# A change to a kernel

A Trainium2 kernel in raw Bass for eight cores. Each change is traced through the code before it is run; then its result is given, and at the end why.

## The inputs

From the reference program:

~~~python
kernel_name = 'mk_macaron_d2_jaxref_r8_1ef8f4'
~~~

The reference program's inputs, by name, type and shape, before any split over the cores:

~~~text
L0_attn_x: float32 [16, 512, 128]
L0_attn_in_proj_w: float32 [384, 128]
L0_attn_in_proj_b: float32 [384]
L0_attn_out_proj_w: float32 [128, 128]
L0_attn_out_proj_b: float32 [128]
L0_ffn_Wq: float32 [128, 128]
L0_ffn_Wk: float32 [128, 128]
L0_ffn_Wv: float32 [128, 128]
L0_ffn_Wo: float32 [128, 128]
L0_ffn_Wff: float32 [128, 128]
L1_attn_ln1_w: float32 [128]
L1_attn_ln1_b: float32 [128]
L1_attn_wq: float32 [128, 128]
L1_attn_bq: float32 [128]
L1_attn_wk: float32 [128, 128]
L1_attn_bk: float32 [128]
L1_attn_wv: float32 [128, 128]
L1_attn_bv: float32 [128]
L1_attn_wo: float32 [128, 128]
L1_attn_bo: float32 [128]
L1_attn_ln2_w: float32 [128]
L1_attn_ln2_b: float32 [128]
L1_attn_fc_w: float32 [128, 512]
L1_attn_fc_b: float32 [512]
L1_attn_proj_w: float32 [512, 128]
L1_attn_proj_b: float32 [128]
L1_ffn_w_gate: float32 [352, 128]
L1_ffn_w_up: float32 [352, 128]
L1_ffn_w_down: float32 [128, 352]
~~~

## The kernel

This version passes the check below. Parts that the changes do not touch are left out, as marked.

~~~python
from contextlib import ExitStack
import numpy as np
import concourse.bass as bass
from concourse import mybir
from concourse.alu_op_type import AluOpType as ALU
ACT = mybir.ActivationFunctionType
AX = mybir.AxisListType
F32 = mybir.dt.float32
BF16 = mybir.dt.bfloat16
U32 = mybir.dt.uint32
CORES = 8
P = 128
BATCHES, SEQ, D = 16, 512, 128
NB = BATCHES // CORES
NT = SEQ // P
H, DH = 16, 8
HG = 4
NG = H // HG
EW = DH + 1
VW = 32
PARTS = 3
# ... lines 22 to 25 left out
EPS_DEN = 1e-6
# ... lines 27 to 32 left out
MLP = 512
FF = 352
# ... lines 35 to 102 left out
STAGE1_PE = """
# ... lines 104 to 123 left out
    f_av:2.6 f_xT:3 f_av:2.7 f_scores:2.38 f_q:3 f_k:3 f_scores:2.39 f_v:3 f_scores:2.40-45 f_av:2.8-9
    f_scores:2.46-54 f_av:2.10 f_scores:2.55-56 f_av:2.11 f_scores:2.57-62 f_av:2.12 f_scores:2.63 f_av:2.13
    f_scores:3.0-6 f_av:2.14 f_scores:3.7-8 f_av:2.15 f_scores:3.9-12 wo:2 f_scores:3.13-14 f_av:3.0 zT:2
    f_scores:3.15-17 f_av:3.1 ff:2 f_scores:3.18-20 f_av:3.2-3 f_scores:3.21-30 f_av:3.4-5 f_scores:3.31-38 f_av:3.6
# ... lines 128 to 176 stand in the diff
        name, at = text.split(":")
        n, _, indices = at.partition(".")
        first, _, last = indices.partition("-")
# ... lines 180 to 183 left out
    for step in steps(STAGE1_PE):
        if step[0] in RING_STEPS:
            banks[step] = len(banks) % RING
    return banks
def macaron(nc,
# ... lines 189 to 193 left out
    with ExitStack() as ctx:
        x = ctx.enter_context(nc.sbuf_tensor("x", [P, NB * NT * D], F32))
        ident = ctx.enter_context(nc.sbuf_tensor("ident", [P, P], F32))
        neg_half = ctx.enter_context(nc.sbuf_tensor("neg_half", [P, NT], F32))
# ... lines 198 to 200 left out
        x_loaded = [ctx.enter_context(nc.semaphore(f"x_loaded{i}")) for i in range(NB)]
        ident_done, consts = (ctx.enter_context(nc.semaphore(name)) for name in ("ident_done", "consts"))
        with nc.Block() as block:
# ... lines 204 to 209 left out
            def _(pool):
                pool.memset(ident[:, :], 0.0).then_inc(consts, 1)
# ... lines 212 to 237 left out
def attention_layers(nc, env, qx, ffn_weights, attn_weights, fp4_weights, wT, wdT, x_loaded):
    x, ident, neg_half, ident_done, consts, used = env
    wq_in, wk_in, wv_in, wo_in, wff_in = ffn_weights
    inw, inb, outw, outb = attn_weights
    with ExitStack() as ctx:
        def sb(name, shape, dt=F32):
            return ctx.enter_context(nc.sbuf_tensor(name, shape, dt))
        def sem(name):
            used.append(ctx.enter_context(nc.semaphore(name)))
            return used[-1]
# ... lines 248 to 250 left out
        def bank(step, n, i=0):
# ... lines 252 to 266 left out
        stats_done, bn_done, vare_done, rstd_done, xn_done, xT_pe, xT_done = (
            sem(name) for name in ("stats_done", "bn_done", "vare_done", "rstd_done", "xn_done", "xT_pe", "xT_done"))
        proj_pe = {w: sem(f"proj_pe_{w}") for w in "qkv"}
        part1, part2, part3, rest_done, spilled = (
            {w: sem(f"{name}_{w}") for w in "qk"} for name in ("part1", "part2", "part3", "rest_done", "spilled"))
# ... lines 272 to 282 left out
        f_loaded, f_wo_loaded, f_permuted, vs_zeroed = (
            sem(name) for name in ("f_loaded", "f_wo_loaded", "f_permuted", "vs_zeroed"))
        f_v_done, f_sc_pe, f_max_done, f_exp_done = (
            sem(f"f_{name}") for name in ("v_done", "sc_pe", "max_done", "exp_done"))
        f_inv_done, f_vs_done, f_av_pe, f_u_done = (
            sem(f"f_{name}") for name in ("inv_done", "vs_done", "av_pe", "u_done"))
        f_wo_pe, f_zT_pe, f_zT_done, f_ff_pe = (sem(f"f_{name}") for name in ("wo_pe", "zT_pe", "zT_done", "ff_pe"))
        f_z_done, f_ssq_done, f_ssq_bounded, f_rn_done = (
            [sem(f"f_{name}{i}") for i in range(2)] for name in ("z_done", "ssq_done", "ssq_bounded", "rn_done"))
        f_gelu_done, f_x_updated = sem("f_gelu_done"), sem("f_x_updated")
# ... lines 293 to 305 left out
        a_loaded, a_turned_pe, masks_done, a_wt_done, va_ones, minus_done, minus_rows = (
            sem(name) for name in ("a_loaded", "a_turned_pe", "masks_done", "a_wt_done", "va_ones",
                                   "minus_done", "minus_rows"))
        a_v_done, a_max_pe, a_max_done = sem("a_v_done"), sem("a_max_pe"), sem("a_max_done")
        padded = sem("padded")
        a_mp1, a_mp2, a_mp3, a_mp4 = (sem(f"a_{name}") for name in ("mpart1", "mrest_done", "mpart2", "mpart3"))
        a_mT_pe, a_mT_done = sem("a_mT_pe"), sem("a_mT_done")
        a_mrow = [sem(f"a_mrow{g}") for g in range(NG)]
        a_sc_pe, a_exp_done, a_causal_done, a_av_pe, a_u_done = (
            sem(f"a_{name}") for name in ("sc_pe", "exp_done", "causal_done", "av_pe", "u_done"))
        a_uT_pe, a_rden_done, a_cx_done = sem("a_uT_pe"), sem("a_rden_done"), sem("a_cx_done")
        a_cT_pe, a_cT_done, a_wo_pe = sem("a_cT_pe"), sem("a_cT_done"), sem("a_wo_pe")
        a_biased_done, a_x_updated = sem("a_biased_done"), sem("a_x_updated")
        stacked = [[sem(f"stacked{i}_{c}") for c in range(len(STACK_HEADS))] for i in range(NB)]
# ... lines 320 to 330 left out
        def _(sp):
# ... lines 332 to 345 left out
            def rows_of_minus_one():
                sp.wait_ge(minus_done, 1)
                sp.wait_ge(padded, 2 * NB)
                for t in ks:
                    sp.dma_start(t[MROW:P, :, :], minus[:, :].unsqueeze(1).broadcast_to([PARTS, H, SEQ])).then_inc(minus_rows, 16)
# ... lines 351 to 494 left out
        def _(act):
            act.wait_ge(consts, CONSTS)
            act.activation(warm[:, :], neg_half[:, :], ACT.Exp)
            def f_exps(n, r):
# ... lines 499 to 502 left out
                act.activation(pt[q % NBUF][:, j, i * SEQ:(i + 1) * SEQ], bank("f_scores", n, r), ACT.Exp,
                               bias=f_negmax[:, r % 16:r % 16 + 1],
# ... lines 505 to 545 left out
            def a_first_part(n, w):
# ... lines 547 to 550 left out
                act.activation(parts[w][:, 0, :], bank(f"a_{w}", n), ACT.Identity,
                               bias=(a_bq if w == "q" else a_bk)[:, 0:1]).then_inc(part1[w], 1)
# ... lines 553 to 613 left out
        def _(dve):
# ... lines 615 to 681 left out
                dve.tensor_copy(f_z[:, :, :], bank("wo", n).rearrange("p (t d) -> p t d", d=D)).then_inc(f_z_done[0], 1)
# ... lines 683 to 694 left out
            def q_stats():
# ... lines 696 to 807 left out
        def _(pe):
            pe.wait_ge(ident_done, 1)
            freed = {}
            def take(step, n, i, semaphore, value):
                at = banks[step, n, i]
                if at in freed:
                    pe.wait_ge(*freed[at])
                freed[at] = (semaphore, value)
                return ps_ring[:, at, :]
            def turn(dst, src, done):
                for t in range(NT):
                    last = pe.transpose(dst[:, t * P:(t + 1) * P], src(t), ident[:, :])
                last.then_inc(done, 1)
# ... lines 821 to 1008 left out
def fp4_weight_buffers(ctx, nc, used, space):
    def sb(name, shape):
        return ctx.enter_context(nc.sbuf_tensor(f"w4_{name}", shape, F32))
# ... lines 1012 to 1019 left out
def w4_load(queue, w4, w_gate, w_up, w_down):
    raw, loaded = w4["raw"], w4["loaded"]
    queue.wait_ge(w4["zeroed"], 1)
    for m, w in enumerate((w_gate, w_up)):
# ... lines 1024 to 1026 left out
        queue.dma_start(raw[0:LAST, base + (CH - 1) * D:base + CH * D], w[(CH - 1) * P:FF, :]).then_inc(loaded, 16)
    queue.dma_start(raw[:, DOWN:COLS], w_down).then_inc(loaded, 16)
def w4_quantise(dve, w4):
    raw, y, magic, amax, scale, inv, chain = (
# ... lines 1031 to 1036 left out
    dve.tensor_reduce(amax[:, :, 0], blocks(raw), AX.X, ALU.max, apply_absolute_value=True).then_inc(chain, 1)
    dve.wait_ge(chain, 1)
    dve.tensor_scalar(scale[:, :, :], amax[:, :, :], 1.0 / FP4_MAX, SCALE_MIN, ALU.mult, ALU.max).then_inc(chain, 1)
    dve.wait_ge(chain, 2)
    dve.tensor_scalar(inv[:, :, :], amax[:, :, :], TIE_DOWN / FP4_MAX, TIE_DOWN * SCALE_MIN,
                      ALU.mult, ALU.max).then_inc(chain, 1)
    dve.wait_ge(chain, 3)
    dve.reciprocal(inv[:, :, :], inv[:, :, :]).then_inc(chain, 1)
    dve.wait_ge(chain, 4)
    dve.tensor_tensor(blocks(y), blocks(raw), over(inv), ALU.mult).then_inc(chain, 1)
# ... lines 1047 to 1050 left out
    dve.tensor_scalar(magic[:, :], magic[:, :], 1.0, MAGIC, ALU.max, ALU.mult).then_inc(chain, 1)
    dve.wait_ge(chain, 7)
    dve.tensor_tensor(y[:, :], y[:, :], magic[:, :], ALU.add).then_inc(chain, 1)
    dve.wait_ge(chain, 8)
    dve.tensor_tensor(y[:, :], y[:, :], magic[:, :], ALU.subtract).then_inc(chain, 1)
    dve.wait_ge(chain, 9)
    dve.tensor_tensor(blocks(y), blocks(y), over(scale), ALU.mult).then_inc(chain, 1)
# ... lines 1058 to 1068 left out
def w4_copy(dve, w4, banks, wT, wdT):
    copied = w4["copied"]
    dve.wait_ge(w4["turned"], 3)
    for m in range(2):
        dve.tensor_copy(wT[:, m * FF:(m + 1) * FF], banks[m][:, 0:FF]).then_inc(copied, 1)
# ... lines 1074 to 1080 left out
    for name, shape in (("bnst", [P, NT, 6]), ("mv", [P, NT, 2]), ("vare", [P, NT]), ("rstd", [P, NT]),
                        ("amax", [P, XB, 1]), ("scale", [P, XB, 1]), ("over", [P, XB, 1]), ("inv", [P, XB, 1]),
                        ("T0", [P, SEQ])):
# ... lines 1084 to 1092 left out
def x_stats(dve, qx, n):
# ... lines 1094 to 1101 left out
    dve.tensor_scalar(qx["vare"][:, :], qx["mv"][:, :, 1], EPS_LN, None, ALU.add).then_inc(qx["vare_done"], 1)
# ... lines 1103 to 1107 left out
def x_normalise(dve, qx, n):
# ... lines 1109 to 1111 left out
    for t in range(NT):
        dve.tensor_scalar(qx["xn"][:, t * D:(t + 1) * D], qx["x"][:, batch_cols(n, t)], qx["mv"][:, t, 0:1],
                          qx["rstd"][:, t:t + 1], ALU.subtract, ALU.mult).then_inc(qx["xn_done"], 1)
def x_scales(dve, qx, n, i):
# ... lines 1116 to 1121 left out
    if i == 1:
        dve.wait_ge(qx["amax_done"], n + 1)
        dve.tensor_scalar(qx["over"][:, :, :], qx["amax"][:, :, :], TIE_DOWN / FP4_MAX, TIE_DOWN * SCALE_MIN,
                          ALU.mult, ALU.max).then_inc(qx["over_done"], 1)
    if i == 2:
        dve.wait_ge(qx["over_done"], n + 1)
        dve.reciprocal(qx["inv"][:, :, :], qx["over"][:, :, :]).then_inc(qx["inv_done"], 1)
def x_divide(pool, qx, n):
# ... lines 1130 to 1132 left out
    pool.tensor_scalar(qx["scale"][:, :, :], qx["amax"][:, :, :], 1.0 / FP4_MAX, SCALE_MIN,
                       ALU.mult, ALU.max).then_inc(qx["scale_done"], 1)
    pool.wait_ge(qx["inv_done"], n + 1)
    pool.tensor_tensor(x_blocks(qx["y"]), x_blocks(qx["xn"]), x_over(qx["inv"]), ALU.mult).then_inc(qx["divided"], 1)
def x_round(dve, qx, n, i):
# ... lines 1138 to 1142 left out
    if i == 1:
        dve.wait_ge(qx["exponent"], n + 1)
        dve.tensor_scalar(m[:, :], m[:, :], 1.0, MAGIC, ALU.max, ALU.mult).then_inc(qx["magic"], 1)
    if i == 2:
        dve.wait_ge(qx["magic"], n + 1)
        dve.tensor_tensor(y[:, :], y[:, :], m[:, :], ALU.add).then_inc(qx["shifted"], 1)
# ... lines 1149 to 1151 left out
def x_rescale(pool, qx, n):
# ... lines 1153 to 1156 left out
    pool.tensor_tensor(x_blocks(qx["q"]), x_blocks(qx["y"]), x_over(qx["scale"]), ALU.mult).then_inc(qx["quantised"], 1)
def fp4_and_linear_layers(nc, env, qx, wT, wdT, out, stored, l_weights):
    x, ident, neg_half, ident_done, consts, used = env
    (ln1_w, ln1_b, wq_in, bq_in, wk_in, bk_in, wv_in, bv_in, wo_in, bo_in, ln2_w, ln2_b, fc_w, fc_b, proj_w,
     proj_b) = l_weights
    with ExitStack() as ctx:
        def sb(name, shape, dt=F32):
            return ctx.enter_context(nc.sbuf_tensor(f"s2_{name}", shape, dt))
        def sem(name):
            used.append(ctx.enter_context(nc.semaphore(f"s2_{name}")))
            return used[-1]
        def ps(name):
            return ctx.enter_context(nc.psum_tensor(f"s2_{name}", [P, SEQ], F32))
# ... lines 1170 to 1175 stand in the diff
        qx["T1"] = sb("x_T1", [P, SEQ])
        silu = [sb(f"silu{i}", [P, FF]) for i in range(2)]
        h, hy, hm, hq = ([sb(f"{name}{i}", [P, FF]) for i in range(NT)] for name in ("h", "hy", "hm", "hq"))
        h_amax, h_scale, h_over, h_inv = (
            [sb(f"{name}{i}", [P, HB, 1]) for i in range(NT)] for name in ("h_amax", "h_scale", "h_over", "h_inv"))
        hqT = [sb(f"hqT{i}", [P, CH * P]) for i in range(2)]
        minus_magic_done = sem("minus_magic_done")
        h_amax_done, h_scale_done, h_over_done, h_inv_done = (
            sem(name) for name in ("h_amax_done", "h_scale_done", "h_over_done", "h_inv_done"))
        h_divided, h_exponent, h_magic, h_shifted, h_rounded, h_quantised = (
            sem(name) for name in ("h_divided", "h_exponent", "h_magic", "h_shifted", "h_rounded", "h_quantised"))
        gateup_pe, silu_done, h_done = sem("gateup_pe"), sem("silu_done"), sem("h_done")
        hT_pe, hT_done, down_pe, q_x_updated = sem("hT_pe"), sem("hT_done"), sem("down_pe"), sem("q_x_updated")
        wraw, wqkv = sb("wraw", [P, 3, D]), sb("wqkv", [P, 3, D])
        wo, wfc, wproj = sb("wo", [P, D]), sb("wfc", [P, MLP]), sb("wproj", [P, MCH, D])
# ... lines 1191 to 1193 left out
        bias, ones = sb("bias", [PARTS, BIASES * D], BF16), sb("ones", [PARTS, P], BF16)
        l_bnst = [sb(f"l_bnst{i}", [P, NT, 6]) for i in range(3)]
        l_mv = [sb(f"l_mv{i}", [P, NT, 2]) for i in range(3)]
        l_vare, l_rstd, l_shift = ([sb(f"l_{name}{i}", [P, NT]) for i in range(3)] for name in ("vare", "rstd", "shift"))
        normed = sb("normed", [P, NB * NT * D])
        z, z2 = sb("z", [P, NT * D]), sb("z2", [P, NT * D])
# ... lines 1200 to 1211 stand in the diff
            sem(name) for name in ("loaded", "cols_loaded", "permuted", "ones_done", "split_done", "bias_done"))
        l_stats_done, l_bn_done, l_vare_done, l_rstd_done, l_shift_done, applied = (
            [sem(f"l_{name}{i}") for i in range(3)]
# ... lines 1215 to 1224 stand in the diff
        def over(small, count):
            return small.broadcast_to([P, count, QB])
        def blocks(t):
            return t[:, :].rearrange("p (b q) -> p b q", q=QB)
        def multiply1(eng, n, t):
# ... lines 1230 to 1246 stand in the diff
            for i, w in enumerate((wq_in, wk_in, wv_in)):
                sp.dma_start(wraw[:, i, :], w).then_inc(loaded, 16)
            with nc.allow_non_contiguous_dma(reason="a bias by dim, then head"):
# ... lines 1250 to 1259 left out
            sp.dma_start(wo[:, :], wo_in).then_inc(cols_loaded, 16)
# ... lines 1261 to 1263 left out
            for i in range(BIASES):
                sp.dma_start(bias[:, i * D:(i + 1) * D], bparts[i:i + 1, :, :]).then_inc(bias_done, 16)
            for i in range(NB):
                sp.wait_ge(q_x_updated, NB + i + 1)
                sp.dma_start(out[i].rearrange("(t p) d -> p t d", p=P),
                             x[:, cols(i, 0, NT)].rearrange("p (t d) -> p t d", d=D)).then_inc(stored, 16)
            sp.wait_ge(stored, 16 * NB)
        @block.gpsimd
# ... lines 1272 to 1279 stand in the diff
                if n >= 1:
                    pool.wait_ge(h_quantised, j + 1 - NT)
                pool.tensor_scalar(h_scale[t][:, :, :], h_amax[t][:, :, :], 1.0 / FP4_MAX, SCALE_MIN,
                                   ALU.mult, ALU.max).then_inc(h_scale_done, 1)
                pool.wait_ge(h_inv_done, j + 1)
                pool.tensor_tensor(blocks(hy[t]), blocks(h[t]), over(h_inv[t][:, :, :], HB),
                                   ALU.mult).then_inc(h_divided, 1)
            def scale_h(n, t):
# ... lines 1288 to 1292 left out
                pool.tensor_tensor(blocks(hq[t]), blocks(hy[t]), over(h_scale[t][:, :, :], HB),
                                   ALU.mult).then_inc(h_quantised, 1)
# ... lines 1295 to 1297 left out
                    pool.wait_ge(applied[i], NT * n)
                pool.tensor_tensor(l_rstd[i][:, :], l_vare[i][:, :], neg_half[:, :], ALU.pow).then_inc(l_rstd_done[i], 1)
            def features(n, t):
# ... lines 1301 to 1320 stand in the diff
                    pool.wait_ge(l_x_updated, n)
                pool.tensor_tensor(x_plus[:, :], x[:, cols(n, 0, NT)], x1[n][:, :], ALU.add).then_inc(x_plus_done, 1)
            pool.wait_ge(consts, CONSTS)
            for step, n, t in steps(STAGE2_POOL):
                if step == "q_scale":
                    x_rstd(pool, qx, n)
                if step == "divide_x":
                    x_divide(pool, qx, n)
                if step == "scale_x":
                    x_rescale(pool, qx, n)
                if step == "divide_h":
                    divide_h(n, t)
                if step == "scale_h":
                    scale_h(n, t)
                if step == "l_scale":
                    l_ln_scale(n, t)
                if step == "features":
                    features(n, t)
                if step == "mult1":
# ... lines 1340 to 1349 stand in the diff
        def _(act):
            act.wait_ge(minus_magic_done, 1)
            def q_turned_x(n):
# ... lines 1353 to 1355 left out
                act.activation(qx[f"T{n % 2}"][:, :], ps_turn[:, :], ACT.Copy).then_inc(qx["T_done"], 1)
            def q_silu(n, t):
                j = NT * n + t
# ... lines 1359 to 1365 stand in the diff
                               scale=MAGIC).then_inc(h_magic, 1)
            def q_turned_h(n, t):
                j = NT * n + t
# ... lines 1369 to 1371 left out
                act.activation(hqT[t % 2][:, 0:(CH - 1) * P], ps_hT[:, 0:(CH - 1) * P], ACT.Copy)
                act.activation(hqT[t % 2][0:LAST, (CH - 1) * P:CH * P],
                               ps_hT[0:LAST, (CH - 1) * P:CH * P], ACT.Copy).then_inc(hT_done, 1)
# ... lines 1375 to 1385 left out
            def l_turned_z(n):
# ... lines 1387 to 1391 left out
                act.activation(xnT[:, :], ps_turn[:, :], ACT.Identity, bias=ln_col[:, 1:2],
                               scale=ln_col[:, 0:1]).then_inc(zT_done, 1)
            def l_project(n, t):
                act.wait_ge(qkv_pe, NT * n + t + 1)
                if n >= 1:
                    act.wait_ge(f_done, NT * (n - 1) + t + 1)
# ... lines 1398 to 1412 stand in the diff
                    act.wait_ge(fc_pe, MCH * n)
                act.activation(z2T[:, :], ps_turn[:, :], ACT.Identity, bias=ln_col[:, 3:4],
                               scale=ln_col[:, 2:3]).then_inc(z2T_done, 1)
            def l_gelu(n, c):
# ... lines 1417 to 1419 left out
                act.activation(gT[:, c, :], ps_pair[c % 2][:, :], ACT.Gelu, bias=fcb[:, c:c + 1]).then_inc(gelu_done, 1)
            for step, n, t in steps(STAGE2_ACT):
                if step == "q_xT":
# ... lines 1423 to 1444 left out
        def _(dve):
            def stats(n, bnst, mv, vare, src, stats_done, bn_done, vare_done, free, count):
                if count > 0:
                    dve.wait_ge(free, count)
# ... lines 1449 to 1454 left out
                dve.tensor_scalar(vare[:, :], mv[:, :, 1], EPS_LN, None, ALU.add).then_inc(vare_done, 1)
            def l_stats(n, i, src):
                stats(n, l_bnst[i], l_mv[i], l_vare[i], src, l_stats_done[i], l_bn_done[i], l_vare_done[i],
                      applied[i], NT * n)
            def q_stats(n):
                if n >= NB:
                    dve.wait_ge(l_x_updated, n - NB + 1)
                x_stats(dve, qx, n)
            def stats_of_x(n):
                dve.wait_ge(q_x_updated, n + 1)
                l_stats(n, 0, lambda t: x[:, cols(n, t)])
            def stats_of_normed(n):
                dve.wait_ge(applied[0], NT * (n + 1))
                l_stats(n, 1, lambda t: normed[:, cols(n, t)])
            def h_multiply(n, t):
                j = NT * n + t
# ... lines 1471 to 1477 stand in the diff
                if n >= 1:
                    dve.wait_ge(h_scale_done, j + 1 - NT)
                dve.tensor_reduce(h_amax[t][:, :, 0], blocks(h[t]), AX.X, ALU.max,
                                  apply_absolute_value=True).then_inc(h_amax_done, 1)
            def h_max_over(n, t):
                dve.wait_ge(h_amax_done, NT * n + t + 1)
                dve.tensor_scalar(h_over[t][:, :, :], h_amax[t][:, :, :], TIE_DOWN / FP4_MAX, TIE_DOWN * SCALE_MIN,
                                  ALU.mult, ALU.max).then_inc(h_over_done, 1)
            def h_invert(n, t):
                dve.wait_ge(h_over_done, NT * n + t + 1)
                dve.reciprocal(h_inv[t][:, :, :], h_over[t][:, :, :]).then_inc(h_inv_done, 1)
            def h_exponents(n, t):
                dve.wait_ge(h_divided, NT * n + t + 1)
                dve.tensor_scalar(hm[t][:, :].bitcast(U32), hy[t][:, :].bitcast(U32), EXPONENT, None,
                                  ALU.bitwise_and).then_inc(h_exponent, 1)
            def h_shift(n, t):
                dve.wait_ge(h_magic, NT * n + t + 1)
                dve.scalar_tensor_tensor(out=hy[t][:, :], in0=hm[t][:, :], scalar=MAGIC, in1=hy[t][:, :],
                                         op0=ALU.add, op1=ALU.add).then_inc(h_shifted, 1)
            def h_round(n, t):
# ... lines 1498 to 1500 left out
            def q_update_x(n):
                dve.wait_ge(down_pe, NT * (n + 1))
                xc = x[:, cols(n, 0, NT)]
                dve.scalar_tensor_tensor(out=xc, in0=ps_down[:, :], scalar=0.5, in1=xc,
                                         op0=ALU.mult, op1=ALU.add).then_inc(q_x_updated, 1)
# ... lines 1506 to 1522 left out
            def l_apply(n):
                dve.wait_ge(l_rstd_done[0], n + 1)
                for t in range(NT):
                    dve.tensor_scalar(normed[:, cols(n, t)], x[:, cols(n, t)], l_mv[0][:, t, 0:1], l_rstd[0][:, t:t + 1],
                                      ALU.subtract, ALU.mult).then_inc(applied[0], 1)
            def l_shift_of(n, i):
                dve.wait_ge(l_rstd_done[i], n + 1)
                dve.scalar_tensor_tensor(out=l_shift[i][:, :], in0=l_mv[i][:, :, 0], scalar=-1.0, in1=l_rstd[i][:, :],
                                         op0=ALU.mult, op1=ALU.mult).then_inc(l_shift_done[i], 1)
            def sum1(n, t):
# ... lines 1533 to 1551 stand in the diff
            def stats_of_x1(n):
                dve.wait_ge(x1_done, n + 1)
                l_stats(n, 2, lambda t: x1[n][:, t * D:(t + 1) * D])
            def l_update_x(n):
# ... lines 1556 to 1562 stand in the diff
                if step == "bias":
                    bias_parts()
                if step == "q_stats":
                    q_stats(n)
                if step == "q_apply":
                    x_normalise(dve, qx, n)
                if step == "scales_x":
                    x_scales(dve, qx, n, t)
                if step == "round_x":
# ... lines 1572 to 1590 left out
                if step == "l_apply":
                    l_apply(n)
                if step == "z_stats":
                    stats_of_normed(n)
                if step == "shift":
                    l_shift_of(n, t)
                if step == "mult1":
                    multiply1(dve, n, t)
                if step == "sum1":
# ... lines 1600 to 1609 stand in the diff
                    stats_of_x1(n)
                if step == "l_x":
                    l_update_x(n)
        @block.tensor
        def _(pe):
            pe.wait_ge(ident_done, 1)
            free = {}
            def take(bank, semaphore, value):
                if bank in free:
                    pe.wait_ge(*free[bank])
                free[bank] = (semaphore, value)
            def turn(src, done):
                for t in range(NT):
                    last = pe.transpose(ps_turn[:, t * P:(t + 1) * P], src[:, t * D:(t + 1) * D], ident[:, :])
                last.then_inc(done, 1)
            def q_turn_x(n):
                take("turn", qx["T_done"], n + 1)
                pe.wait_ge(qx["quantised"], n + 1)
# ... lines 1628 to 1636 stand in the diff
            def q_turn_h(n, t):
                j = NT * n + t
                take("hT", hT_done, j + 1)
                pe.wait_ge(h_quantised, j + 1)
                for c in range(CH):
                    rows = P if c < CH - 1 else LAST
                    last = pe.transpose(ps_hT[0:rows, c * P:(c + 1) * P], hq[t][:, c * P:c * P + rows], ident[:, :])
# ... lines 1644 to 1653 left out
            def l_turn_z(n):
                take("turn", zT_done, n + 1)
                pe.wait_ge(applied[1], NT * (n + 1))
                turn(z, zT_pe)
            def l_qkv(n, t):
                take(t % 2, v_done, NT * n + t + 1)
# ... lines 1660 to 1675 stand in the diff
                    pe.wait_ge(cols_loaded, 16 * COL_LOADS)
                pe.wait_ge(attT_done, n + 1)
                for t in range(NT):
                    pe.matmul(ps_out[:, t * D:(t + 1) * D], attT[:, t * P:(t + 1) * P], wo[:, :], start=True, stop=False)
                    last = pe.matmul(ps_out[:, t * D:(t + 1) * D], ones[:, :], bias[:, 3 * D:4 * D],
                                     start=False, stop=True)
                last.then_inc(wo_pe, 1)
            def l_turn_z2(n):
                take("turn", z2T_done, n + 1)
# ... lines 1685 to 1703 left out
            for step, n, t in steps(STAGE2_PE):
                if step == "q_xT":
                    q_turn_x(n)
                if step == "gateup":
                    q_gate_up(n, t)
                if step == "hT":
                    q_turn_h(n, t)
                if step == "down":
                    q_down(n, t)
                if step == "zT":
# ... lines 1714 to 1721 stand in the diff
                    l_turn_z2(n)
                if step == "fc":
                    l_fc(n, t)
                if step == "proj":
# ... lines 1726 to 1733 left out
def kernel(**inputs):
# ... lines 1735 to 1738 left out
    for name in _INS:
        a = np.ascontiguousarray(inputs[name])
        shape = (NB, SEQ, D) if name == "L0_attn_x" else a.shape
# ... lines 1742 to 1749 left out
~~~

## The check

Each version is built for the chip and then run in the instruction-level simulator with its race detector on. The run must end, and the outputs must be finite and agree with the reference within bounds. A version can fail by a data race, a semaphore race, a deadlock, NaN or inf, wrong values, a read of memory that it has not written, or a refusal by the build. The simulator fills memory that was never written with NaN and refuses most reads of bytes that still belong to an earlier tile.

## Change 1, to the kernel above

~~~diff
--- before.py
+++ after.py
@@ -128,49 +128,49 @@
     f_scores:3.39 f_av:3.7 f_scores:3.40-46 f_av:3.8-9 f_scores:3.47-54 f_av:3.10 f_scores:3.55-57 f_av:3.11
     f_scores:3.58-62 f_av:3.12 f_scores:3.63 f_av:3.13-15 wo:3 zT:3 ff:3 q_xT:0
 """
+GATE_UP_BANKS = (("gate", "up"), (0, 1))
+PE_SUMS = (1, 3)
 XB, HB, MCH = NT * D // QB, FF // QB, MLP // P
 ROW_LOADS, COL_LOADS = 8, 8
 BIASES = 5
 STAGE2_POOL = """
-    q_scale:1 divide_x:1 divide_h:0.0 scale_h:0.0 divide_h:0.1 scale_x:1 divide_h:0.2-3 scale_h:0.1-3 divide_h:1.0-2
-    scale_h:1.0-2 divide_h:1.3 l_scale:0.0 scale_h:1.3 l_scale:0.1 l_scale:1.0-1 features:0.0-3 mult1:0.1 mult1:0.3
-    mult2:0.1 mult2:0.3 features:1.0-3 den:0 mult1:1.1 divide:0 mult1:1.3 mult2:1.1 mult2:1.3 x_plus:0 l_scale:0.2
-    den:1 divide:1 l_scale:1.2 x_plus:1 q_scale:2 divide_x:2 scale_x:2 q_scale:3 divide_x:3 divide_h:2.0-1 scale_x:3
-    scale_h:2.0 divide_h:2.2 scale_h:2.1 divide_h:2.3 scale_h:2.2-3 divide_h:3.0-1 scale_h:3.0 divide_h:3.2
-    scale_h:3.1 divide_h:3.3 scale_h:3.2-3
+    q_scale:1 scale_x:1 scale_h:0.0 scale_h:0.1-2 scale_h:0.3 scale_h:1.0 l_scale:0.0 scale_h:1.1 scale_h:1.2-3
+    l_scale:0.1 l_scale:1.0 features:0.0-1 l_scale:1.1 features:0.2 features:0.3 dprod:0 mult1:0.2 qn:0 features:1.0-1
+    features:1.2 features:1.3 dprod:1 mult1:1.2 qn:1 l_scale:0.2 x_plus:0 l_scale:1.2 q_scale:2 x_plus:1 scale_x:2
+    q_scale:3 scale_x:3 scale_h:2.0 scale_h:2.1-2 scale_h:2.3 scale_h:3.0-1 scale_h:3.2-3
 """
 STAGE2_ACT = """
-    silu:0.0-1 magic:0.0 silu:0.2-3 q_xT:1 hT:0.0 magic:0.1 silu:1.0 magic:0.2-3 silu:1.1 hT:0.1 silu:1.2 hT:0.2
-    magic:1.0 silu:1.3 magic:1.1 hT:0.3 magic:1.2 hT:1.0-1 magic:1.3 hT:1.2-3 z:0 zT:0 project:0.0-2 z:1 project:0.3
-    zT:1 project:1.0-3 attT:0 z2:0 z2T:0 attT:1 gelu:0.0-3 z2:1 z2T:1 gelu:1.0-3 q_xT:2 silu:2.0-1 magic:2.0 silu:2.2
-    magic:2.1 silu:2.3 hT:2.0 q_xT:3 magic:2.2 hT:2.1 magic:2.3 silu:3.0 hT:2.2 silu:3.1 hT:2.3 magic:3.0 silu:3.2
-    magic:3.1 silu:3.3 hT:3.0 magic:3.2 hT:3.1 magic:3.3 hT:3.2-3
+    silu:0.0-2 magic:0.0 silu:0.3 magic:0.1 q_xT:1 magic:0.2 hT:0.0 silu:1.0 hT:0.1 magic:0.3 silu:1.1 hT:0.2 silu:1.2
+    magic:1.0 hT:0.3 silu:1.3 magic:1.1-2 hT:1.0 magic:1.3 hT:1.1-3 z:0 zT:0 project:0.0-3 z:1 zT:1 project:1.0-3
+    attT:0 z2:0 z2T:0 gelu:0.0-1 attT:1 gelu:0.2-3 z2:1 z2T:1 gelu:1.0-3 q_xT:2 silu:2.0-2 magic:2.0 silu:2.3
+    magic:2.1 q_xT:3 magic:2.2 silu:3.0 hT:2.0-1 magic:2.3 silu:3.1-2 magic:3.0 silu:3.3 hT:2.2 magic:3.1 hT:2.3
+    magic:3.2 hT:3.0-1 magic:3.3 hT:3.2-3
 """
 STAGE2_DVE = """
-    q_stats:1 q_apply:1 scales_x:1.0 h:0.0 scales_x:1.1 h_max:0.0 scales_x:1.2 h_over:0.0 operands:0 h_inv:0.0
-    round_x:1.0 h:0.1 h_exponent:0.0 h_max:0.1 round_x:1.1 h_shift:0.0 h_over:0.1 round_x:1.2 h_round:0.0 round_x:1.3
-    h:0.2 h_inv:0.1 h_max:0.2 bias:0 h:0.3 h_over:0.2 h_max:0.3 h_exponent:0.1 h_over:0.3 h_inv:0.2-3 h_shift:0.1
-    h_exponent:0.2 h_round:0.1 h:1.0 h_exponent:0.3 h_shift:0.2 h_max:1.0 h_shift:0.3 h:1.1 h_round:0.2-3 h_over:1.0
-    h_max:1.1 h_inv:1.0 h_over:1.1 h:1.2 h_inv:1.1 h_max:1.2 h_exponent:1.0-1 h_over:1.2 h_inv:1.2 h_shift:1.0 h:1.3
-    h_shift:1.1 h_exponent:1.2 h_round:1.0-1 h_shift:1.2 h_max:1.3 h_round:1.2 h_over:1.3 q_x:0 h_inv:1.3 l_stats:0
-    h_exponent:1.3 h_shift:1.3 l_apply:0 h_round:1.3 z_stats:0 shift:0.1 q_x:1 l_stats:1 l_apply:1 z_stats:1 shift:1.1
-    mult1:0.0 sum1:0.0 mult1:0.2 sum1:0.1-2 mult2:0.0 sum1:0.3 sum2:0.0 mult2:0.2 sum2:0.1-3 mult1:1.0 sum1:1.0
-    mult1:1.2 invert:0 sum1:1.2 mult2:1.0 sum1:1.1 sum2:1.0 mult2:1.2 sum1:1.3 x1:0 sum2:1.2 x1_stats:0 sum2:1.1
-    sum2:1.3 shift:0.2 invert:1 x1:1 x1_stats:1 shift:1.2 l_x:0 q_stats:2 q_apply:2 scales_x:2.0-2 round_x:2.0-3 l_x:1
-    q_stats:3 q_apply:3 scales_x:3.0-2 h:2.0 h_max:2.0 h_over:2.0 round_x:3.0 h_inv:2.0 round_x:3.1 h:2.1
-    h_exponent:2.0 h_max:2.1 round_x:3.2 h_shift:2.0 h_over:2.1 h_round:2.0 h_inv:2.1 round_x:3.3 h:2.2 h_exponent:2.1
-    h_max:2.2 h_over:2.2 h_shift:2.1 h_inv:2.2 h_round:2.1 h:2.3 h_exponent:2.2 h_max:2.3 h_over:2.3 h_inv:2.3
-    h_shift:2.2 h_round:2.2 h_exponent:2.3 h_shift:2.3 h:3.0 h_round:2.3 h_max:3.0 h_over:3.0 h_inv:3.0 h:3.1
-    h_max:3.1 h_exponent:3.0 h_over:3.1 h_inv:3.1 h_shift:3.0 h:3.2 h_exponent:3.1 h_max:3.2 h_round:3.0 h_shift:3.1
-    h_over:3.2 h:3.3 h_inv:3.2 h_max:3.3 h_round:3.1 h_exponent:3.2 h_over:3.3 h_shift:3.2 h_inv:3.3 h_round:3.2 q_x:2
-    h_exponent:3.3 h_shift:3.3 h_round:3.3 q_x:3
+    q_stats:1 q_apply:1 scales_x:1.0-2 h:0.0 h_max:0.0 h_over:0.0 h_inv:0.0 round_x:1.0-3 h:0.1 h_max:0.1 h_over:0.1
+    h_inv:0.1 bias:0 operands:0 h_exponent:0.0 h:0.2 h_max:0.2 h_shift:0.0 h_over:0.2 h_round:0.0 h_inv:0.2
+    h_exponent:0.1 h:0.3 h_max:0.3 h_shift:0.1 h_over:0.3 h_round:0.1 h_inv:0.3 h_exponent:0.2 h_shift:0.2 h_round:0.2
+    h:1.0 h_max:1.0 h_over:1.0 h_inv:1.0 h_exponent:0.3 h_shift:0.3 h_round:0.3 h:1.1 h_max:1.1 h_over:1.1 h_inv:1.1
+    h_exponent:1.0 h:1.2 h_max:1.2 h_shift:1.0 h_over:1.2 h_round:1.0 h_inv:1.2 q_x:0 l_stats:0 h_exponent:1.1 h:1.3
+    h_max:1.3 h_shift:1.1 h_over:1.3 h_round:1.1 h_inv:1.3 l_apply:0 h_exponent:1.2 h_shift:1.2 h_round:1.2
+    h_exponent:1.3 h_shift:1.3 h_round:1.3 z_stats:0 shift:0.1 q_x:1 l_stats:1 l_apply:1 z_stats:1 shift:1.1 mult1:0.1
+    mult1:0.0 ksum:0 sum1:0.0 mult1:0.3 den:0.0-2 sum1:0.2 mult2:0.1 mult2:0.0 mult2:0.3 mult2:0.2 mult1:1.1 mult1:1.0
+    ksum:1 sum1:1.0 mult1:1.3 x1:0 x1_stats:0 den:1.0-2 sum1:1.2 mult2:1.1 mult2:1.0 mult2:1.3 mult2:1.2 shift:0.2
+    x1:1 x1_stats:1 shift:1.2 l_x:0 q_stats:2 q_apply:2 scales_x:2.0-2 round_x:2.0-3 l_x:1 q_stats:3 h:2.0 h_max:2.0
+    h_over:2.0 h_inv:2.0 q_apply:3 scales_x:3.0-2 h:2.1 h_max:2.1 h_over:2.1 h_inv:2.1 round_x:3.0-3 h_exponent:2.0
+    h:2.2 h_max:2.2 h_shift:2.0 h_over:2.2 h_round:2.0 h_inv:2.2 h_exponent:2.1 h:2.3 h_max:2.3 h_shift:2.1 h_over:2.3
+    h_round:2.1 h_inv:2.3 h_exponent:2.2 h_shift:2.2 h_round:2.2 h:3.0 h_max:3.0 h_over:3.0 h_inv:3.0 h_exponent:2.3
+    h_shift:2.3 h_round:2.3 h:3.1 h_max:3.1 h_over:3.1 h_inv:3.1 h_exponent:3.0 h:3.2 h_max:3.2 h_shift:3.0 h_over:3.2
+    h_round:3.0 h_inv:3.2 h_exponent:3.1 h:3.3 h_max:3.3 h_shift:3.1 h_over:3.3 h_round:3.1 h_inv:3.3 h_exponent:3.2
+    h_shift:3.2 h_round:3.2 q_x:2 h_exponent:3.3 h_shift:3.3 h_round:3.3 q_x:3
 """
 STAGE2_PE = """
-    gateup:0.0-3 q_xT:1 hT:0.0 gateup:1.0 down:0.0 gateup:1.1 hT:0.1 down:0.1 gateup:1.2 hT:0.2 down:0.2 gateup:1.3
-    hT:0.3 down:0.3 hT:1.0-1 down:1.0 hT:1.2 down:1.1-2 hT:1.3 down:1.3 zT:0 qkv:0.0-3 zT:1 qkv:1.0-3 attT:0 wo:0
-    z2T:0 attT:1 fc:0.0-1 wo:1 proj:0.0 fc:0.2-3 proj:0.1-3 z2T:1 fc:1.0-3 proj:1.0-3 q_xT:2 gateup:2.0-3 hT:2.0
-    q_xT:3 down:2.0 hT:2.1 gateup:3.0 down:2.1 hT:2.2 gateup:3.1 down:2.2 hT:2.3 gateup:3.2 down:2.3 gateup:3.3
-    hT:3.0-1 down:3.0 hT:3.2 down:3.1 hT:3.3 down:3.2-3
+    gateup:0.0-2 q_xT:1 gateup:0.3 hT:0.0 gateup:1.0 down:0.0 hT:0.1-2 gateup:1.1-2 hT:0.3 down:0.1-3 gateup:1.3
+    hT:1.0-1 down:1.0 hT:1.2 down:1.1 hT:1.3 down:1.2-3 zT:0 qkv:0.0-3 zT:1 qkv:1.0-3 sum1:0.1 sum1:0.3 attT:0.1
+    attT:0.0 attT:0.3 attT:0.2 sum1:1.1 sum1:1.3 wo:0 z2T:0 fc:0.0-3 attT:1.1 attT:1.0 attT:1.3 attT:1.2 wo:1
+    proj:0.0-3 z2T:1 fc:1.0-2 proj:1.0 fc:1.3 proj:1.1-3 q_xT:2 gateup:2.0-3 q_xT:3 hT:2.0 gateup:3.0 hT:2.1
+    gateup:3.1 down:2.0 hT:2.2 gateup:3.2-3 down:2.1 hT:2.3 hT:3.0 down:2.2-3 hT:3.1 down:3.0 hT:3.2 down:3.1 hT:3.3
+    down:3.2-3
 """
 def steps(order):
     for text in order.split():
@@ -1170,6 +1170,7 @@
         ps_gate, ps_up, ps_hT, ps_down = ps("gate"), ps("up"), ps("hT"), ps("down")
         ps_turn, ps_out = ps("turn_bank"), ps("out_bank")
         ps_pair = [ps(f"pair{i}") for i in range(2)]
+        gate_banks, up_banks = (ps_gate, ps_pair[0]), (ps_up, ps_pair[1])
         minus_magic = sb("minus_magic", [P, 1])
         for name in ("xn", "y", "m", "q"):
             qx[name] = sb(f"x_{name}", [P, NT * D])
@@ -1200,12 +1201,14 @@
         xnT, z2T, attT = sb("xnT", [P, SEQ]), sb("z2T", [P, SEQ]), sb("attT", [P, SEQ])
         below, e, r = sb("below", [P, 2, 2 * D]), sb("e", [P, NT, 2 * D]), sb("r", [P, NT, 2 * D])
         f = [sb(f"f{i}", [P, NT, 2, 1, D]) for i in range(NB)]
-        va = [sb(f"va{i}", [P, NT, EW, 1, H]) for i in range(NB)]
-        prod = [sb(f"prod{i}", [P, EW * DH * H]) for i in range(NT)]
-        kv = [sb(f"kv{i}", [P, 1, EW, DH]) for i in range(NT)]
-        sums = sb("att_sums", [P, NT, H, EW])
-        den, rden = sb("den", [P, NT * H, 1]), sb("rden", [P, NT * H, 1])
-        att = sb("att", [P, NT * D])
+        va = [sb(f"va{i}", [P, NT, DH, H]) for i in range(NB)]
+        prod = [sb(f"prod{i}", [P, DH * D]) for i in range(NT)]
+        kv = [sb(f"kv{i}", [P, DH, DH]) for i in range(NT)]
+        for name, t in zip(("gate", "up"), PE_SUMS):
+            kv[t] = {"gate": ps_gate, "up": ps_up}[name][:, 0:DH * DH].rearrange("p (e d) -> p e d", d=DH)
+        ksum, dprod, qn = ([sb(f"{name}{i}", shape) for i in range(NB)] for name, shape in (
+            ("ksum", [P, NT, DH]), ("dprod", [P, NT * H, DH]), ("qn", [P, NT * H, DH])))
+        den, dene, rden = ([sb(f"{name}{i}", [P, NT * H]) for i in range(NB)] for name in ("den", "dene", "rden"))
         x1 = [sb(f"x1_{i}", [P, NT * D]) for i in range(NB)]
         gT, x_plus = sb("gT", [P, MCH, SEQ]), sb("x_plus", [P, NT * D])
         loaded, cols_loaded, permuted, ones_done, split_done, bias_done = (
@@ -1215,10 +1218,11 @@
             for name in ("stats_done", "bn_done", "vare_done", "rstd_done", "shift_done", "applied"))
         zT_pe, zT_done, qkv_pe, below_done, er_done, v_done, f_done = (
             sem(name) for name in ("zT_pe", "zT_done", "qkv_pe", "below_done", "er_done", "v_done", "f_done"))
-        mult1_done, kv_done, mult2_done, out_done = (
-            [sem(f"{name}{i}") for i in range(NT)] for name in ("mult1_done", "kv_done", "mult2_done", "out_done"))
-        den_done, rden_done, att_done, attT_pe, attT_done, wo_pe, x1_done = (
-            sem(name) for name in ("den_done", "rden_done", "att_done", "attT_pe", "attT_done", "wo_pe", "x1_done"))
+        mult1_done, kv_done, mult2_done, attT_pe = (
+            [sem(f"{name}{i}") for i in range(NT)] for name in ("mult1_done", "kv_done", "mult2_done", "attT_pe"))
+        ksum_done, dprod_done, den_done, dene_done, rden_done, qn_done, attT_done, wo_pe, x1_done = (
+            sem(name) for name in ("ksum_done", "dprod_done", "den_done", "dene_done", "rden_done", "qn_done",
+                                   "attT_done", "wo_pe", "x1_done"))
         z2T_pe, z2T_done, fc_pe, gelu_done, proj_pe, x_plus_done, l_x_updated = (
             sem(name) for name in ("z2T_pe", "z2T_done", "fc_pe", "gelu_done", "proj_pe", "x_plus_done", "l_x_updated"))
         cols = batch_cols
@@ -1230,17 +1234,28 @@
             eng.wait_ge(f_done, NT * n + t + 1)
             eng.wait_ge(v_done, NT * n + t + 1)
             if n >= 1:
-                eng.wait_ge(out_done[t], n)
-            shape = [P, EW, DH, H]
-            eng.tensor_tensor(prod[t][:, :].rearrange("p (e d h) -> p e d h", e=EW, d=DH),
-                              f[n][:, t, 1, :, :].rearrange("p o (d h) -> p o d h", d=DH).broadcast_to(shape),
-                              va[n][:, t, :, :, :].broadcast_to(shape), ALU.mult).then_inc(mult1_done[t], 1)
+                eng.wait_ge(attT_pe[t], n)
+            keys = f[n][:, t, 1, 0, :].rearrange("p (d h) -> p d h", d=DH)
+            if t in PE_SUMS:
+                shape = [P, H, DH, DH]
+                eng.tensor_tensor(prod[t][:, :].rearrange("p (h e d) -> p h e d", h=H, e=DH),
+                                  keys.rearrange("p d h -> p h d").unsqueeze(2).broadcast_to(shape),
+                                  va[n][:, t, :, :].rearrange("p e h -> p h e").unsqueeze(3).broadcast_to(shape),
+                                  ALU.mult).then_inc(mult1_done[t], 1)
+            else:
+                shape = [P, DH, DH, H]
+                eng.tensor_tensor(prod[t][:, :].rearrange("p (e d h) -> p e d h", e=DH, d=DH),
+                                  keys.unsqueeze(1).broadcast_to(shape),
+                                  va[n][:, t, :, :].unsqueeze(2).broadcast_to(shape),
+                                  ALU.mult).then_inc(mult1_done[t], 1)
         def multiply2(eng, n, t):
             eng.wait_ge(kv_done[t], n + 1)
-            shape = [P, H, EW, DH]
-            eng.tensor_tensor(prod[t][:, :].rearrange("p (h e d) -> p h e d", h=H, e=EW),
-                              f[n][:, t, 0, :, :].rearrange("p o (h d) -> p h o d", d=DH).broadcast_to(shape),
-                              kv[t][:, :, :, :].broadcast_to(shape), ALU.mult).then_inc(mult2_done[t], 1)
+            eng.wait_ge(qn_done, n + 1)
+            shape = [P, DH, H, DH]
+            eng.tensor_tensor(prod[t][:, :].rearrange("p (d h e) -> p d h e", d=DH, h=H),
+                              qn[n][:, t * H:(t + 1) * H, :].rearrange("p h d -> p d h").unsqueeze(3).broadcast_to(shape),
+                              kv[t][:, :, :].rearrange("p e d -> p d e").unsqueeze(2).broadcast_to(shape),
+                              ALU.mult).then_inc(mult2_done[t], 1)
         block = ctx.enter_context(nc.Block())
         @block.sync
         def _(sp):
@@ -1272,8 +1287,6 @@
         def _(pool):
             pool.memset(minus_magic[:, :], -MAGIC).then_inc(minus_magic_done, 1)
             pool.memset(ones[:, :], 1.0).then_inc(ones_done, 1)
-            for t in va:
-                pool.memset(t[:, :, DH, :, :], 1.0).then_inc(ones_done, 1)
             def divide_h(n, t):
                 j = NT * n + t
                 pool.wait_ge(h_amax_done, j + 1)
@@ -1301,20 +1314,18 @@
                 pool.wait_ge(er_done, NT * n + t + 1)
                 pool.tensor_tensor(f[n][:, t, :, 0, :], e[:, t, :].rearrange("p (a c) -> p a c", a=2),
                                    r[:, t, :].rearrange("p (a c) -> p a c", a=2), ALU.add).then_inc(f_done, 1)
-            def denominators(n):
-                for t in range(NT):
-                    pool.wait_ge(out_done[t], n + 1)
-                if n >= 1:
-                    pool.wait_ge(rden_done, n)
-                pool.tensor_scalar(den[:, :, 0], sums[:, :, :, DH].rearrange("p t h -> p (t h)"), EPS_DEN, None,
-                                   ALU.add).then_inc(den_done, 1)
-            def divide(n):
+            def denominator_products(n):
+                pool.wait_ge(ksum_done, n + 1)
+                shape = [P, NT, H, DH]
+                pool.tensor_tensor(dprod[n][:, :, :].rearrange("p (t h) d -> p t h d", t=NT),
+                                   f[n][:, :, 0, 0, :].rearrange("p t (h d) -> p t h d", d=DH),
+                                   ksum[n][:, :, :].unsqueeze(2).broadcast_to(shape), ALU.mult).then_inc(dprod_done, 1)
+            def normalise_queries(n):
                 pool.wait_ge(rden_done, n + 1)
-                if n >= 1:
-                    pool.wait_ge(attT_pe, n)
-                pool.tensor_tensor(att[:, :].rearrange("p (a d) -> p a d", d=DH),
-                                   sums[:, :, :, 0:DH].rearrange("p t h d -> p (t h) d"),
-                                   rden[:, :, :].broadcast_to([P, NT * H, DH]), ALU.mult).then_inc(att_done, 1)
+                pool.tensor_tensor(qn[n][:, :, :].rearrange("p (t h) d -> p t h d", t=NT),
+                                   f[n][:, :, 0, 0, :].rearrange("p t (h d) -> p t h d", d=DH),
+                                   rden[n][:, :].rearrange("p (t h) -> p t h", t=NT).unsqueeze(3).broadcast_to(
+                                       [P, NT, H, DH]), ALU.mult).then_inc(qn_done, 1)
             def add_x1(n):
                 pool.wait_ge(x1_done, n + 1)
                 if n >= 1:
@@ -1340,10 +1351,10 @@
                     multiply1(pool, n, t)
                 if step == "mult2":
                     multiply2(pool, n, t)
-                if step == "den":
-                    denominators(n)
-                if step == "divide":
-                    divide(n)
+                if step == "dprod":
+                    denominator_products(n)
+                if step == "qn":
+                    normalise_queries(n)
                 if step == "x_plus":
                     add_x1(n)
         @block.scalar
@@ -1359,7 +1370,7 @@
                 act.wait_ge(gateup_pe, j + 1)
                 if j >= 2:
                     act.wait_ge(h_done, j - 1)
-                act.activation(silu[t % 2][:, :], ps_gate[:, 0:FF], ACT.Silu).then_inc(silu_done, 1)
+                act.activation(silu[t % 2][:, :], gate_banks[t % 2][:, 0:FF], ACT.Silu).then_inc(silu_done, 1)
             def q_magic(n, t):
                 act.wait_ge(h_exponent, NT * n + t + 1)
                 act.activation(hm[t][:, :], hm[t][:, :], ACT.Relu, bias=minus_magic[:, 0:1],
@@ -1398,15 +1409,16 @@
                 bank = ps_pair[t % 2]
                 act.activation(below[:, t % 2, :], bank[:, 0:2 * D], ACT.Relu, scale=-1.0).then_inc(below_done, 1)
                 act.activation(r[:, t, :], bank[:, 0:2 * D], ACT.Relu)
-                act.activation(va[n][:, t, 0:DH, 0, :], bank[:, 2 * D:3 * D].rearrange("p (e h) -> p e h", h=H),
+                act.activation(va[n][:, t, :, :], bank[:, 2 * D:3 * D].rearrange("p (e h) -> p e h", h=H),
                                ACT.Copy).then_inc(v_done, 1)
                 act.wait_ge(below_done, NT * n + t + 1)
                 act.activation(e[:, t, :], below[:, t % 2, :], ACT.Exp, scale=-1.0).then_inc(er_done, 1)
             def l_turned_att(n):
-                act.wait_ge(attT_pe, n + 1)
+                for t in range(NT):
+                    act.wait_ge(attT_pe[t], n + 1)
                 if n >= 1:
                     act.wait_ge(wo_pe, n)
-                act.activation(attT[:, :], ps_turn[:, :], ACT.Copy).then_inc(attT_done, 1)
+                act.activation(attT[:, :], ps_hT[:, :], ACT.Copy).then_inc(attT_done, 1)
             def l_turned_z2(n):
                 act.wait_ge(z2T_pe, n + 1)
                 if n >= 1:
@@ -1471,7 +1483,7 @@
                 dve.wait_ge(silu_done, j + 1)
                 if n >= 1:
                     dve.wait_ge(h_divided, j + 1 - NT)
-                dve.tensor_tensor(h[t][:, :], silu[t % 2][:, :], ps_up[:, 0:FF], ALU.mult).then_inc(h_done, 1)
+                dve.tensor_tensor(h[t][:, :], silu[t % 2][:, :], up_banks[t % 2][:, 0:FF], ALU.mult).then_inc(h_done, 1)
             def h_max(n, t):
                 j = NT * n + t
                 dve.wait_ge(h_done, j + 1)
@@ -1533,19 +1545,22 @@
                 dve.wait_ge(mult1_done[t], n + 1)
                 if n >= 1:
                     dve.wait_ge(mult2_done[t], n)
-                dve.tensor_reduce(kv[t][:, 0, :, :], prod[t][:, :].rearrange("p (e d h) -> p e d h", e=EW, d=DH),
+                dve.tensor_reduce(kv[t][:, :, :], prod[t][:, :].rearrange("p (e d h) -> p e d h", e=DH, d=DH),
                                   AX.X, ALU.add).then_inc(kv_done[t], 1)
-            def sum2(n, t):
-                dve.wait_ge(mult2_done[t], n + 1)
-                if n >= 1:
-                    dve.wait_ge(att_done, n)
-                dve.tensor_reduce(sums[:, t, :, :], prod[t][:, :].rearrange("p (h e d) -> p h e d", h=H, e=EW),
-                                  AX.X, ALU.add).then_inc(out_done[t], 1)
-            def invert(n):
-                dve.wait_ge(den_done, n + 1)
-                if n >= 1:
-                    dve.wait_ge(att_done, n)
-                dve.reciprocal(rden[:, :, :], den[:, :, :]).then_inc(rden_done, 1)
+            def key_sums(n):
+                dve.wait_ge(f_done, NT * (n + 1))
+                dve.tensor_reduce(ksum[n][:, :, :], f[n][:, :, 1, 0, :].rearrange("p t (d h) -> p t d h", d=DH),
+                                  AX.X, ALU.add).then_inc(ksum_done, 1)
+            def denominators(n, i):
+                if i == 0:
+                    dve.wait_ge(dprod_done, n + 1)
+                    dve.tensor_reduce(den[n][:, :], dprod[n][:, :, :], AX.X, ALU.add).then_inc(den_done, 1)
+                if i == 1:
+                    dve.wait_ge(den_done, n + 1)
+                    dve.tensor_scalar(dene[n][:, :], den[n][:, :], EPS_DEN, None, ALU.add).then_inc(dene_done, 1)
+                if i == 2:
+                    dve.wait_ge(dene_done, n + 1)
+                    dve.reciprocal(rden[n][:, :], dene[n][:, :]).then_inc(rden_done, 1)
             def l_add_attention(n):
                 dve.wait_ge(wo_pe, n + 1)
                 dve.tensor_tensor(x1[n][:, :], ps_out[:, :], normed[:, cols(n, 0, NT)], ALU.add).then_inc(x1_done, 1)
@@ -1556,7 +1571,6 @@
                 dve.wait_ge(proj_pe, n + 1)
                 dve.wait_ge(x_plus_done, n + 1)
                 dve.tensor_tensor(x[:, cols(n, 0, NT)], ps_down[:, :], x_plus[:, :], ALU.add).then_inc(l_x_updated, 1)
-            dve.wait_ge(ones_done, 1 + NB)
             for step, n, t in steps(STAGE2_DVE):
                 if step == "operands":
                     l_operands()
@@ -1600,10 +1614,10 @@
                     sum1(n, t)
                 if step == "mult2":
                     multiply2(dve, n, t)
-                if step == "sum2":
-                    sum2(n, t)
-                if step == "invert":
-                    invert(n)
+                if step == "ksum":
+                    key_sums(n)
+                if step == "den":
+                    denominators(n, t)
                 if step == "x1":
                     l_add_attention(n)
                 if step == "x1_stats":
@@ -1628,9 +1642,10 @@
                 turn(qx["q"], qx["T_pe"])
             def q_gate_up(n, t):
                 j = NT * n + t
-                take("gateup", h_done, j + 1)
+                for name in GATE_UP_BANKS[t % 2]:
+                    take(name, h_done, j + 1)
                 pe.wait_ge(qx["T_done"], n + 1)
-                for bank, m in ((ps_gate, 0), (ps_up, 1)):
+                for bank, m in ((gate_banks[t % 2], 0), (up_banks[t % 2], 1)):
                     last = pe.matmul(bank[:, 0:FF], qx[f"T{n % 2}"][:, t * P:(t + 1) * P],
                                      wT[:, m * FF:(m + 1) * FF], start=True, stop=True)
                 last.then_inc(gateup_pe, 1)
@@ -1660,16 +1675,28 @@
                 if n == 0 and t == 0:
                     pe.wait_ge(permuted, 3)
                     pe.wait_ge(bias_done, 16 * BIASES)
-                    pe.wait_ge(ones_done, 1 + NB)
+                    pe.wait_ge(ones_done, 1)
                 pe.wait_ge(zT_done, n + 1)
                 bank = ps_pair[t % 2]
                 pe.matmul(bank[:, 0:3 * D], xnT[:, t * P:(t + 1) * P],
                           wqkv[:, :, :].rearrange("p i d -> p (i d)"), start=True, stop=False)
                 pe.matmul(bank[:, 0:3 * D], ones[:, :], bias[:, 0:3 * D], start=False, stop=True).then_inc(qkv_pe, 1)
-            def l_turn_att(n):
-                take("turn", attT_done, n + 1)
-                pe.wait_ge(att_done, n + 1)
-                turn(att, attT_pe)
+            def l_sum_heads(n, t):
+                take({1: "gate", 3: "up"}[t], mult2_done[t], n + 1)
+                pe.wait_ge(mult1_done[t], n + 1)
+                bank = {1: ps_gate, 3: ps_up}[t]
+                for c in range(H):
+                    last = pe.matmul(bank[:, 0:DH * DH], ident[:, :], prod[t][:, c * DH * DH:(c + 1) * DH * DH],
+                                     start=(c == 0), stop=(c == H - 1))
+                last.then_inc(kv_done[t], 1)
+            def l_sum_and_turn(n, t):
+                if "hT" not in free or free["hT"] != (attT_done, n + 1):
+                    take("hT", attT_done, n + 1)
+                pe.wait_ge(mult2_done[t], n + 1)
+                for c in range(DH):
+                    last = pe.matmul(ps_hT[:, t * P:(t + 1) * P], prod[t][:, c * D:(c + 1) * D], ident[:, :],
+                                     start=(c == 0), stop=(c == DH - 1))
+                last.then_inc(attT_pe[t], 1)
             def l_out(n):
                 take("out", x1_done, n + 1)
                 if n == 0:
@@ -1714,8 +1741,10 @@
                     l_turn_z(n)
                 if step == "qkv":
                     l_qkv(n, t)
+                if step == "sum1":
+                    l_sum_heads(n, t)
                 if step == "attT":
-                    l_turn_att(n)
+                    l_sum_and_turn(n, t)
                 if step == "wo":
                     l_out(n)
                 if step == "z2T":
~~~

### Trace

1. Hunks in order.
 - The orders STAGE2_POOL, _ACT, _DVE and _PE are rewritten. GATE_UP_BANKS and PE_SUMS are new.
 - `gate_banks, up_banks` add the two pair banks to the gate/up matmuls.
 - `va`, `prod` and `kv` lose the ones column. `kv[1]` and `kv[3]` become views of ps_gate and ps_up. `ksum`, `dprod`, `qn`, `den`, `dene` and `rden` exist per batch. `att_sums` and `att` go.
 - Semaphores: `out_done`, `att_done` go; `ksum_done`, `dprod_done`, `dene_done`, `qn_done` and a list `attT_pe` arrive.
 - multiply1 and multiply2 change layout. The Pool ones memsets of `va` go.
 - Pool gets `denominator_products` and `normalise_queries`, dispatched by "dprod" and "qn".
 - ACT reads `gate_banks[t % 2]`, writes the new `va`, and copies attT out of ps_hT.
 - DVE reads `up_banks[t % 2]`; `sum2` and `invert` become `key_sums` and `denominators`; the wait on ones goes.
 - PE takes banks by name and gets `l_sum_heads` and `l_sum_and_turn`.

2. Gate and up banks. PE runs gateup 0.0 (gate, up), 0.1 (banks 0, 1), then 0.2, whose take waits `h_done` >= 1. h(0,0) waits `silu_done` >= 1, so both the ACT read of ps_gate and the DVE read of ps_up are over. The last trip of batch 1 leaves gate/up at `h_done` 7 (j=6) and banks 0/1 at 8 (j=7). `l_qkv(0,0)` takes bank 0 and waits 8. This closes.

3. PE sums. sum1:0.1 takes "gate" with `h_done` 7 and leaves `(mult2_done[1], 1)`. sum1:1.1 waits that value. gateup:2.0 then waits `mult2_done[1]` >= 2. Bank "up" is the same with t=3. Eight matmuls accumulate in one group per bank, the first with start, over 64 columns, so no second group shares the bank.

4. Is a PSUM operand given to an engine that cannot read it? The Trainium skill's PSUM page bars GpSimd from PSUM. The Pool order holds only mult1:0.2 and mult1:1.2 and no mult2, and `multiply1` touches `prod`, `f` and `va`, all SBUF. DVE's mult2 has one PSUM input, `kv`, beside `qn` in SBUF. Both are legal.

5. Layouts. For t=1, `prod` is (h e d), so chunk c of 64 is head c and the sum over c gives kv(e, d), matching the view. For t=0 the reduce runs over innermost h into (e, d). multiply2 writes (d h e); chunk c of 128 is (h e) for d=c, and eight matmuls against ident sum over d and turn the result. Values hold: qn carries 1/(den+eps), with den = sum over d of q*ksum.

6. Reuse of `prod[t]`. mult1(1,t) waits `attT_pe[t]` >= 1, which follows the turn of batch 0. mult2 waits `kv_done[t]`, which follows the sum of the same data. ksum reads f after `f_done` >= 4(n+1). The attT group in ps_hT takes "hT" once, since `free["hT"]` equals `(attT_done, n + 1)` for the next three t. Each t has its own columns and its groups run one after another, so a later start clears bits that no open group still needs.

7. Space and semaphores: removed about 7.5 KB per partition, added about 10 KB; the total cannot be formed from the printed lines.

8. Now the Pool order, token by token. The old one began `q_scale:1 divide_x:1 divide_h:0.0 scale_h:0.0 ...`. The new one begins `q_scale:1 scale_x:1 scale_h:0.0 scale_h:0.1-2 scale_h:0.3 scale_h:1.0 l_scale:0.0`. Searching the whole new string: no `divide_x` and no `divide_h` for any n. The dispatch is kept: `if step == "divide_x": x_divide(pool, qx, n)` and `if step == "divide_h": divide_h(n, t)`. Neither branch is now reached.

9. Who else performs the division? `divide_h` is defined inside the Pool function and is the printed writer of `h_scale[t]` and of `hy[t]` as the quotient, with `.then_inc(h_scale_done, 1)` and `.then_inc(h_divided, 1)`. The new DVE order has h, h_max, h_over, h_inv, then h_exponent; no divide token appears there, and the ACT and PE orders have none. The diff adds no other increment of `h_divided`; the changed DVE `h_multiply` only increments `h_done`. Is the wait perhaps gone too? It is not: `def h_exponents(n, t): dve.wait_ge(h_divided, NT * n + t + 1)` stands.

10. DVE by hand: q_stats:1, q_apply:1, scales_x:1.0-2, h:0.0 (`h_done` 1), h_max:0.0, h_over:0.0, h_inv:0.0 (`h_inv_done` 1), then round_x:1.0-3. Step i=0 of `x_round` is left out, so whether it waits on `qx["divided"]` is not visible; `x_divide` for n=1 is not run in any case. If it passes, DVE reaches h_exponent:0.0 and waits `h_divided` >= 1 while the value stays 0.

11. Effect on the others. ACT's magic:0.0 waits `h_exponent` >= 1, never met. Pool's scale_x:1 and scale_h:0.0 follow rounding that DVE does not reach. PE's hT:0.0 waits `h_quantised` >= 1. Even without h_exponent, h(1,0) waits `h_divided` >= 1 and h_max(1,0) waits `h_scale_done` >= 1. All queues stand still.

12. Could a race or bad read come earlier? Up to the stall the new accesses are gateup 0.1 into the pair banks and its readers; these are guarded as in step 2. The ksum, qn and kv code lies behind the stall.

13. Weighing: the bank sharing, layouts and reuse waits all close. The one fault is certain on every schedule: `h_divided` has waiters but its only printed incrementer is no longer called. The forecast is a deadlock at the start of the second stage, at DVE's round_x:1.0 or h_exponent:0.0. What could overturn it is an unseen line doing the division inside another step, which the removed tokens' own functions make unlikely.

Verdict before the run: it deadlocks (chance of passing: 4 in 100).

### Result

The version deadlocked.

~~~text
DeadlockException: Deadlock detected!
simulate(): machine quiescent with 26 timeline(s) still parked — deadlock:
  core 0 I-4585: parked on SemWait { wait: SyncWait { sync_type: semaphore, id: 235, ant_name: Some("s2_split_done"), wait_mode: sem_ge_imm, wait_value: Some(5), wait_reg: None }, receive_overhead_ns: 0 }
  core 0 I-4605: parked on SemWait { wait: SyncWait { sync_type: semaphore, id: 111, ant_name: Some("xq_scale_done"), wait_mode: sem_ge_imm, wait_value: Some(2), wait_reg: None }, receive_overhead_ns: 8 }
  core 0 I-4743: parked on SemWait { wait: SyncWait { sync_type: semaphore, id: 219, ant_name: Some("s2_h_exponent"), wait_mode: sem_ge_imm, wait_value: Some(1), wait_reg: None }, receive_overhead_ns: 8 }
  core 0 I-5032: parked on SemWait { wait: SyncWait { sync_type: semaphore, id: 114, ant_name: Some("xq_divided"), wait_mode: sem_ge_imm, wait_value: Some(2), wait_reg: None }, receive_overhead_ns: 7 }
[cut]
~~~

## Trying a fix

Steps 8 to 10 found this. With `divide_x:1` absent, `xq_divided` never reaches 2, and the wait at `round_x:1.0` holds DVE; `xq_scale_done` >= 2, `s2_h_exponent` >= 1 and likely `s2_split_done` >= 5 follow. STAGE2_POOL needs every `divide_x` and `divide_h` again, each before its scale token.

~~~diff
--- before.py
+++ after.py
@@ -135,8 +135,12 @@
 BIASES = 5
 STAGE2_POOL = """
-    q_scale:1 scale_x:1 scale_h:0.0 scale_h:0.1-2 scale_h:0.3 scale_h:1.0 l_scale:0.0 scale_h:1.1 scale_h:1.2-3
+    q_scale:1 divide_x:1 scale_x:1 divide_h:0.0 scale_h:0.0 divide_h:0.1 scale_h:0.1 divide_h:0.2 scale_h:0.2
+    divide_h:0.3 scale_h:0.3 divide_h:1.0 scale_h:1.0 l_scale:0.0 divide_h:1.1 scale_h:1.1 divide_h:1.2 scale_h:1.2
+    divide_h:1.3 scale_h:1.3
     l_scale:0.1 l_scale:1.0 features:0.0-1 l_scale:1.1 features:0.2 features:0.3 dprod:0 mult1:0.2 qn:0 features:1.0-1
-    features:1.2 features:1.3 dprod:1 mult1:1.2 qn:1 l_scale:0.2 x_plus:0 l_scale:1.2 q_scale:2 x_plus:1 scale_x:2
-    q_scale:3 scale_x:3 scale_h:2.0 scale_h:2.1-2 scale_h:2.3 scale_h:3.0-1 scale_h:3.2-3
+    features:1.2 features:1.3 dprod:1 mult1:1.2 qn:1 l_scale:0.2 x_plus:0 l_scale:1.2 q_scale:2 x_plus:1 divide_x:2
+    scale_x:2 q_scale:3 divide_x:3 scale_x:3 divide_h:2.0 scale_h:2.0 divide_h:2.1 scale_h:2.1 divide_h:2.2 scale_h:2.2
+    divide_h:2.3 scale_h:2.3 divide_h:3.0 scale_h:3.0 divide_h:3.1 scale_h:3.1 divide_h:3.2 scale_h:3.2 divide_h:3.3
+    scale_h:3.3
 """
 STAGE2_ACT = """
~~~

Every division runs again, in rising order. In STAGE2_DVE each `h_round` stands before the next trip's `h_exponent`, and each `h_inv` before its own `h_exponent`, so a Pool queue that alternates `divide_h` and `scale_h` closes no cycle. The PE and ACT orders agree with it. No buffer or semaphore is added. The remaining risk is a fault in the new attention part, which the first run never reached, or in a left-out wait. Chance of passing: 88 in 100.

The patched version passed the check.

The pass confirms that the new attention part, which the first run never reached, holds in the simulator; the patched version was not run on a chip. The patch cures the fault. It does not restore the old interleaving: `divide_h:0.2` now stands behind `scale_h:0.1`, where the order before the change had `divide_h:0.2-3` first. That `round_x:1.0` holds the wait is a guess at left-out lines, likely but stated as fact.

## Why change 1 failed

The rule, from the code and the message, is that a wait needs an increment that some queue still issues; a branch that no step name reaches supplies none. Before the change, `STAGE2_POOL` held a divide step for every `scale_x` and `scale_h` step; the change dropped them all. A chip would hang as well: the Trainium skill's page on debugging hangs lists unsatisfiable semaphore waits as a cause.

The trace in hindsight. The forecast of a deadlock was right. Steps 8 and 9 decided it by searching the Pool order for the divide tokens and finding no other incrementer. Steps 2 to 6 judged the banks, layouts and reuse waits sound, and the patched version passed with those lines unchanged.

Step 3 is false in "Eight matmuls": `l_sum_heads` loops over `range(H)` and `H` is 16, so sixteen matmuls form the group. The judgement about the banks does not change.

Step 12 is likely false in "gateup 0.1 into the pair banks and its readers": if DVE parks at `round_x:1.0`, of the readers only ACT's silu:0.1 can run. The DVE reader, h:0.1, follows `round_x:1.0-3`.

Step 13 is false in naming `h_divided` as the one fault: the missing `x_divide` likely stops DVE first, on `xq_divided`.

Step 11 leaves out a more direct block of `scale_x:1`. The message has a wait on `xq_scale_done`, which `x_divide` itself increments, and that wait is likely Pool's at `scale_x:1`. For PE the step names hT:0.0, but PE stops earlier, at `q_xT:1`, which waits on `qx["quantised"]` and so on `scale_x:1`.

Step 10 left `round_x:1.0` open because its lines are left out. The message makes it likely that DVE parks there, before h_exponent:0.0.

To carry over. When a hand-written step order is rewritten, compare each step name with its indices in the old and new strings, and for every step that vanished list the semaphores its function increments and the waits on them that remain.
